# A change to a kernel

A Trainium2 kernel in raw Bass. Each change is traced through the code before it is run; then its result is given, and at the end why.

## The inputs

The reference program's inputs, by name, type and shape:

~~~text
x: float32 [8, 56, 256]
ctx_2048: float32 [8, 1500, 256]
mask_Bx1xSxS2_ff0: float32 [8, 1, 56, 1500]
mask_BxS2_bf1: bool [8, 1500]
mask_BxS2_ik0: int32 [8, 1500]
L0_xattn_Wq: float32 [256, 256]
L0_xattn_bq: float32 [256]
L0_xattn_Wk: float32 [256, 64]
L0_xattn_bk: float32 [64]
L0_xattn_Wv: float32 [256, 64]
L0_xattn_bv: float32 [64]
L0_xattn_Wo: float32 [256, 256]
L0_xattn_bo: float32 [256]
L0_xattn_gamma: float32 [256]
L0_xattn_beta: float32 [256]
L1_xattn_Wq: float32 [256, 256]
L1_xattn_Wk: float32 [256, 256]
L1_xattn_Wv: float32 [256, 256]
L1_xattn_Wo: float32 [256, 256]
L1_xattn_ln_gamma: float32 [256]
L1_xattn_ln_beta: float32 [256]
L1_xattn_gate: float32 [1]
L2_xattn_q_w: float32 [256, 256]
L2_xattn_q_b: float32 [256]
L2_xattn_kv_w: float32 [256, 512]
L2_xattn_kv_b: float32 [512]
L2_xattn_out_w: float32 [256, 256]
L2_xattn_out_b: float32 [256]
L2_xattn_postnorm_w: float32 [256]
L2_xattn_mlp_w1: float32 [256, 1024]
L2_xattn_mlp_b1: float32 [1024]
L2_xattn_mlp_w2: float32 [1024, 256]
L2_xattn_mlp_b2: float32 [256]
L3_xattn_ln1_w: float32 [256]
L3_xattn_ln1_b: float32 [256]
L3_xattn_q_w: float32 [256, 256]
L3_xattn_q_b: float32 [256]
L3_xattn_k_w: float32 [256, 256]
L3_xattn_k_b: float32 [256]
L3_xattn_v_w: float32 [256, 256]
L3_xattn_v_b: float32 [256]
L3_xattn_cproj_w: float32 [256, 256]
L3_xattn_cproj_b: float32 [256]
L3_xattn_ln2_w: float32 [256]
L3_xattn_ln2_b: float32 [256]
L3_xattn_fc_w: float32 [256, 1024]
L3_xattn_fc_b: float32 [1024]
L3_xattn_proj_w: float32 [1024, 256]
L3_xattn_proj_b: float32 [256]
~~~

## The kernel

This version passes the check below. Parts that the changes do not touch are left out, as marked.

~~~python
from contextlib import ExitStack
import concourse.bass as bass
from concourse import mybir
F32 = mybir.dt.float32
F32R = mybir.dt.float32r
BF16 = mybir.dt.bfloat16
U8 = mybir.dt.uint8
I32 = mybir.dt.int32
ALU = mybir.AluOpType
ACT = mybir.ActivationFunctionType
AX = mybir.AxisListType
NB = 8
LQ = 56
LK = 1500
D = 256
KT = D // 128
NT = -(-LK // 128)
LKP = NT * 128
LAST = LK - (NT - 1) * 128
PAIR = 2 * LQ
GW = 8 * LQ
# ... lines 22 to 30 left out
KVCOLS = 1664
VP = {}
for _name, _n in (("bk0", 1), ("bk2", 2), ("bk3", 2), ("bq0", 4), ("bq2", 2), ("bq3", 2), ("g1", 2), ("b1", 2),
                  ("pw", 2), ("ln1w", 2), ("ln1b", 2), ("ln2w", 2), ("ln2b", 2), ("mb2", 8), ("mb3", 8),
                  ("hm", 8), ("hm0", 8), ("e56", LQ), ("ident", 128)):
    VP[_name] = (sum(n for _, n in VP.values()), _n)
VPW = sum(n for _, n in VP.values())
RP = {n: i for i, n in enumerate(("bv0", "bo0", "g0", "be0", "bv2", "ob2", "b22", "bv3", "cb3", "b23", "bv1"))}
RPN = 10
def units(layer):
    if layer != 2:
        return ((0, 500), (500, 500), (1000, 500))
    return ((0, 390), (390, 390), (780, 388), (1168, 388))
# ... lines 44 to 49 stand in the diff
    return ("p", *use)
def keys_of(layer):
    return [project("k", layer, g, c) for g in range(KV[layer] // 128) for c in range(len(KCHUNKS))]
def values_of(layer):
    return [project("v", layer, j) for j in range(NT // 2)]
def mixed(layer, room):
    keys, values = keys_of(layer), values_of(layer)
    return [(keys if c == "k" else values).pop(0) for c in "".join(room)] + keys + values
# ... lines 58 to 60 left out
def fill(steps, work, room):
    assert len(steps) == len(room) and sum(room) == len(work), (len(steps), len(room), sum(room), len(work))
    out, done = [], 0
    for s, n in zip(steps, room):
        out += [s] + work[done:done + n]
        done += n
    return out
def score_steps(layer, group):
# ... lines 69 to 85 stand in the diff
    n = len(work) - before - after
    room = [n * (i + 1) // len(units) - n * i // len(units) for i in range(len(units))]
    return (fill(units, work[:n], room) + work[n:n + before] + [("m", layer, 0)] + work[n + before:])
def batch_order():
    def chain(*names):
        return [("c", int(n[0]), n[1:]) for n in names]
    o = attend_steps(0)
    work = chunk_of_layer1(1) + chunk_of_layer1(2)
    o += fill(chain("0ot", "0norm_a", "0norm_b", "0ont", "0o", "1xt", "1q"), work[:9], C0)
    o += first_scores(1, work[9:], 1, 1) + attend_steps(1)
    work, n = mixed(2, C1), len("".join(C1))
    o += fill(chain("1ot", "1norm", "1ont", "1o", "2xt", "2q", "2lat"), work[:n], [len(r) for r in C1])
    o += first_scores(2, work[n:], 1, 1) + attend_steps(2)
# ... lines 99 to 110 stand in the diff
            + [project("v0", j) for j in range(2)] + units + chunk_of_layer1(0)[:4] + [("m", 0, 0)]
            + chunk_of_layer1(0)[4:])
C0 = (1, 1, 1, 1, 3, 1, 1)
C1 = ("v", "k", "", "k", "v", "kk", "kk")
# ... lines 115 to 117 left out
def fused_attention_kernel(nc, ctx, x, mask0, mask_bool, mask_int, w_kv, w_f, w_mlp, vecs, rows, out):
    with ExitStack() as es:
        def sb(name, shape, dt=F32):
            return es.enter_context(nc.sbuf_tensor(name, shape, dt))
        def pb(name, shape):
            return es.enter_context(nc.psum_tensor(name, shape, F32))
        score = pb("score", [128, 4, 512])
        accum = pb("accum", [128, 512])
        chain = pb("chain", [128, 512])
        proj = pb("proj", [128, 2, 512])
        raw = sb("raw", [128, NT, D])
# ... lines 129 to 132 left out
        k0_hi = sb("k0_hi", [128, LK], F32R)
        k0_lo = sb("k0_lo", [128, LK], F32R)
        k_hi = sb("k_hi", [128, 2, LK + LQ], F32R)
        k_lo = sb("k_lo", [128, 2, LK + LQ], F32R)
        v0 = sb("v0", [128, NT, 8, 9])
        v = sb("v", [128, NT + 1, 16, 17])
        NPR = 4
        probs = sb("probs", [128, NPR, GW])
        q0_hi = sb("q0_hi", [128, 4 * GW], F32R)
        q_x = sb("q_x", [128, 4 * GW], F32R)
        rawmask = sb("rawmask", [128, LK])
        mask_row = sb("mask_row", [33, LK], BF16)
        mask_b = sb("mask_b", [128, LK], BF16)
        mask_i = sb("mask_i", [128, LK + LQ], BF16)
        key_bias = sb("key_bias", [128, 2, NT + 1])
# ... lines 148 to 164 left out
        xt_hi, xt_lo = a_hi[:, :, 0:LQ], a_lo[:, :, 0:LQ]
        hid, hu, ot, qs = probs[:, 0], probs[:, 1], probs[:, 2], probs[:, 2, 0:4 * LQ]
        ql = sb("ql", [128, 4 * LQ])
        qh = sb("qh", [128, 4 * LQ], F32R)
# ... lines 169 to 176 stand in the diff
        rec = sb("rec", [LQ, 16])
        half_pow = sb("half_pow", [128, NT])
        cst = sb("cst", [128, NT, 6])
        cmv = sb("cmv", [128, NT, 2])
        cvar = sb("cvar", [128, NT])
        crs = sb("crs", [128, NT])
        cshift = sb("cshift", [128, NT])
        def vec(name, n=None, p0=0, p1=128):
            a, w = VP[name]
            return vp[p0:p1, a:a + w] if n is None else vp[p0:p1, a + n:a + n + 1]
        def row(name):
            return rp[:, RP[name] * D:(RP[name] + 1) * D]
        ident = vec("ident")
# ... lines 190 to 198 left out
        turn = sems(
            "ctx_loaded", "x_loaded", "mask_loaded", "mlp_loaded", "max_moved", "out_stored",
            "proj_ready", "proj_hi", "proj_free0", "proj_free1",
            "unit_ready", "unit_read", "max_ready", "max_turned", "max_rows",
# ... lines 203 to 216 stand in the diff
        unscaled = raw[:, 4:8, :].rearrange("p (k t) d -> p k (t d)", k=KT)
        with nc.Block() as block:
            @block.sync
            def _(sp):
                sp.dma_start(wmlp[:, 0:KT * KVCOLS], w_kv).then_inc(setup_loaded, 16)
                sp.dma_start(vp[:, :], vecs).then_inc(setup_loaded, 16)
                sp.dma_start(rp[:, 0:RPN * D], rows[0:1, 0:RPN * D].broadcast_to([LQ, RPN * D])).then_inc(setup_loaded, 16)
                sp.dma_start(gate[:, :], rows[0:1, RPN * D:RPN * D + 1].broadcast_to([LQ, 1])).then_inc(setup_loaded, 16)
                sp.dma_start(wf[:, :, :, :].rearrange("p a k n -> p (a k n)"), w_f).then_inc(setup_loaded, 16)
                sp.wait_ge(setup_mem, 6)
                sp.dma_start(k0_hi[120:121, :].bitcast(F32), one_row).then_inc(setup_row, 16)
                sp.dma_start(k0_lo[121:122, :].bitcast(F32), one_row).then_inc(setup_row, 16)
                sp.wait_ge(setup_row, 32)
# ... lines 230 to 236 stand in the diff
                for n, (tile, value) in enumerate(fills):
                    nc.gpsimd.memset(tile, value).then_inc(setup_mem, 1)
                    pool.wait_ge(setup_mem, n + 1)
            @block.scalar
            def _(act):
# ... lines 242 to 244 left out
            def _(dve):
                nc.vector.memset(accum[:, :], 0.0).then_inc(setup_split, 1)
                dve.wait_ge(setup_loaded, 80)
                src = wmlp[:, 0:KT * KVCOLS].rearrange("p (k n) -> p k n", k=KT)
                scaled = raw[:, 0:4, :].rearrange("p (k t) d -> p k (t d)", k=KT)
                for k in range(KT):
                    nc.vector.tensor_scalar(scaled[:, k, :], src[:, k, 128:640], vec("g1", k), None,
                                            ALU.mult).then_inc(setup_split, 1)
                dve.wait_ge(setup_split, 3)
                for k in range(KT):
                    nc.vector.tensor_copy(unscaled[:, k, :], src[:, k, 128:640]).then_inc(setup_split, 1)
                dve.wait_ge(setup_split, 5)
                for k in range(KT):
                    nc.vector.tensor_copy(src[:, k, 128:640], scaled[:, k, :]).then_inc(setup_split, 1)
                dve.wait_ge(setup_split, 7)
                nc.vector.tensor_copy(wkv_hi[:, :, :], src).then_inc(setup_split, 1)
# ... lines 261 to 263 left out
                for k in range(KT):
                    nc.vector.tensor_copy(xt[:, k, :], vec("b1", k).broadcast_to([128, LQ])).then_inc(setup_split, 1)
                e0, _ = VP["e56"]
# ... lines 267 to 270 left out
                nc.vector.tensor_copy(bk1[:, :], chain[:, 0:2]).then_inc(setup_fold, 1)
                nc.vector.tensor_copy(row("bv1"), chain[0:LQ, 256:512]).then_inc(setup_fold, 1)
            @block.tensor
            def _(pe):
                pe.wait_ge(setup_split, 12)
                w = unscaled
                for g in range(2):
                    for k in range(KT):
                        mm = nc.tensor.matmul(chain[:, g:g + 1], w[:, k, g * 128:(g + 1) * 128],
                                              vec("b1", k), start=(k == 0), stop=(k == KT - 1))
                mm.then_inc(setup_pe, 1)
                for k in range(KT):
                    mm = nc.tensor.matmul(chain[0:LQ, 256:512], xt[:, k, :], w[:, k, 256:512],
                                          start=(k == 0), stop=(k == KT - 1))
                mm.then_inc(setup_pe, 1)
        def turn_block(order, batch, ahead):
            looped = batch is not None
            uses, use_no = [s for s in order if s[0] == "p"], {}
            for n, s in enumerate(uses):
                use_no[s] = n
            chain_steps = [s for s in order if s[0] == "c"]
            out_before = {s: n for n, s in enumerate(chain_steps)}
            pe_before = {s: sum(t[2] in ON_PE for t in chain_steps[:n]) for n, s in enumerate(chain_steps)}
            unit_steps = [s for s in order if s[0] == "s"]
            unit_no = {s: n for n, s in enumerate(unit_steps)}
            layers = range(4) if looped else ()
            steps_of = [GROUPS[l] * len(key_tiles(l)) for l in range(4)]
# ... lines 298 to 304 stand in the diff
            def slot_mates(s):
                n = unit_no[s]
                return [m for u, m in unit_no.items() if m < n and (u[2] < 4) == (s[2] < 4)
                        and (n - m) % (4 if s[2] < 4 else 2) == 0]
            def max_before(s):
                before = [m for m in max_steps if order.index(m) < order.index(s)]
                return before[-1] if before else None
            def units_out_before(s):
                return sum(t[0] == "s" for t in order[:order.index(s)])
            def steps_out_before(s):
                return sum(t[0] == "c" for t in order[:order.index(s)])
# ... lines 316 to 318 left out
            def k_bias(l, g):
                return bk1[:, g:g + 1] if l == 1 else vec("bk%d" % l, g)
            with nc.Block() as block:
                @block.sync
                def _(sp):
                    def move_max(g):
                        sp.wait_ge(max_rows, rows_no[("m", 0, g)])
# ... lines 326 to 329 left out
                    sp.dma_start(rawmask[64:64 + LQ, :], mask0[ahead]).then_inc(mask_loaded, 16)
                    sp.dma_start(rawmask[0:1, :].bitcast(I32), mask_int[ahead]).then_inc(mask_loaded, 16)
                    sp.dma_start(rawmask[32:33, 0:LK // 4].bitcast(U8), mask_bool[ahead]).then_inc(mask_loaded, 16)
# ... lines 333 to 337 left out
                    sp.dma_start(raw[:, 0:NT - 1, :],
                                 ctx[ahead][0:128 * (NT - 1), :].rearrange("(t p) d -> p t d", p=128))\
                        .then_inc(ctx_loaded, 16)
                    sp.dma_start(raw[0:LAST, NT - 1, :], ctx[ahead][128 * (NT - 1):LK, :]).then_inc(ctx_loaded, 16)
# ... lines 342 to 351 left out
                def _(pool):
# ... lines 353 to 356 left out
                    for s in order:
                        if s[0] == "q0" or s[0] == "c" and s[2] == "q":
                            l = 0 if s[0] == "q0" else s[1]
                            pool.wait_ge(q_ready, q_no[l])
                            if l == 0:
                                hm = vec("hm0", None, 0, 64).unsqueeze(2).broadcast_to([64, 8, 4 * LQ])
                                src = ql[0:64, :].unsqueeze(1).broadcast_to([64, 8, 4 * LQ])
                                nc.gpsimd.tensor_tensor(q_x[0:64, :].rearrange("p (h c) -> p h c", h=8), src, hm,
                                                        ALU.mult).then_inc(qlo_ready, 1)
                            else:
                                for g in range(2):
                                    hm = vec("hm").unsqueeze(2).broadcast_to([128, 8, LQ])
                                    src = ql[:, g * LQ:(g + 1) * LQ].unsqueeze(1).broadcast_to([128, 8, LQ])
                                    ins = nc.gpsimd.tensor_tensor(
                                        q_x[:, (2 + g) * GW:(3 + g) * GW].rearrange("p (h q) -> p h q", h=8),
                                        src, hm, ALU.mult)
                                ins.then_inc(qlo_ready, 1)
                            pool.wait_ge(qlo_ready, q_no[l])
                        if s[0] == "c" and s[1:] in ((0, "o"), (2, "o"), (3, "o")):
# ... lines 376 to 382 stand in the diff
                            nc.gpsimd.partition_broadcast(mask_b[:, 0:LK], mask_row[32:33, :]).then_inc(mask_wide, 1)
                            pool.wait_ge(mask_wide, 1)
                            nc.gpsimd.partition_broadcast(mask_i[:, 0:LK], mask_row[0:1, :]).then_inc(mask_wide, 1)
                            pool.wait_ge(mask_wide, 2)
                        if s[0] == "stats":
                            rstd(ln_no, crs[:, :], cvar[:, :], half_pow[:, :])
                        if s[0] == "ln":
                            pool.wait_ge(proj_ready, use_no[("p", "ct", NT // 2 - 1)] + 1)
                            pool.wait_ge(shift_ready, 1)
                            for t in range(NT):
                                ins = nc.gpsimd.tensor_scalar(raw[:, t, :], raw[:, t, :], crs[:, t:t + 1],
                                                              cshift[:, t:t + 1], ALU.mult, ALU.add)
                            ins.then_inc(norm_done, 1)
                @block.scalar
                def _(act):
                    def evacuate_hi(s):
# ... lines 399 to 402 left out
                        if kind in ("ct", "at"):
                            src = proj[:, b, :].rearrange("p (t k c) -> p t k c", t=2, k=KT)
# ... lines 405 to 408 left out
                            nc.scalar.activation(dst.rearrange("p k (t c) -> p t k c", t=2), src, ACT.Copy)\
                                .then_inc(proj_hi, 1)
                        elif kind == "k":
                            l, g, c = s[2:]
                            k, w = KCHUNKS[c]
                            if l == 0:
                                nc.scalar.activation(rawmask[64:128, k:k + w], proj[64:128, b, 0:w], ACT.Copy)
                                nc.scalar.activation(k0_hi[0:64, k:k + w], proj[0:64, b, 0:w], ACT.Identity,
                                                     bias=vec("bk0", 0, 0, 64)).then_inc(proj_hi, 1)
                            else:
                                nc.scalar.activation(k_hi[:, g, k:k + w], proj[:, b, 0:w], ACT.Identity,
                                                     bias=k_bias(l, g)).then_inc(proj_hi, 1)
                        elif kind == "v0":
                            j = s[2]
                            nc.scalar.activation(v0[:, 6 * j:6 * j + 6, :, 0:8],
                                                 proj[:, b, 0:384].rearrange("p (t h d) -> p t h d", t=6, h=8),
                                                 ACT.Copy).then_inc(proj_free[b], 1)
                        else:
                            j = s[3]
                            nc.scalar.activation(v[:, 2 * j:2 * j + 2, :, 0:16],
                                                 proj[:, b, :].rearrange("p (t h d) -> p t h d", t=2, h=16),
                                                 ACT.Copy).then_inc(proj_free[b], 1)
                    tanh_no = 0
                    for s in order:
                        if s[0] == "p":
                            evacuate_hi(s)
                        elif s[0] == "t":
# ... lines 436 to 447 stand in the diff
                            nc.scalar.activation(hu[:, :], hu[:, :], ACT.Tanh, scale=GELU_S).then_inc(act_out, 1)
                @block.vector
                def _(dve):
                    linked = [0]
                    def link(ins):
                        linked[0] += 1
                        ins.then_inc(dve_link, 1)
                        dve.wait_ge(dve_link, linked[0])
                    tt, ts, stt, cp = (nc.vector.tensor_tensor, nc.vector.tensor_scalar,
                                       nc.vector.scalar_tensor_tensor, nc.vector.tensor_copy)
                    def evacuate_lo(s):
# ... lines 459 to 462 left out
                        dve.wait_ge(proj_hi, sum(u[1] not in ("v", "v0") for u in uses[:n]) + 1)
                        if kind in ("ct", "at"):
                            src = proj[:, b, :].rearrange("p (t k c) -> p k t c", t=2, k=KT)
# ... lines 466 to 472 left out
                        else:
# ... lines 474 to 479 left out
                            else:
                                stt(k_lo[:, g, k:k + w], proj[:, b, 0:w], k_bias(l, g),
                                    k_hi[:, g, k:k + w].bitcast(F32), ALU.add, ALU.subtract)\
                                    .then_inc(proj_free[b], 1)
                    def unit_max(s):
                        _, l, p, h = s
# ... lines 486 to 488 left out
                        src = slot(s)[0:PAIR, 0:w]
                        if l == 0:
                            ins = nc.vector.tensor_reduce(row_max[:, p, h:h + 1], src, AX.X, ALU.max)
                        else:
                            m = mask_i if l == 2 else mask_b
                            ins = nc.vector.tensor_tensor_reduce(src, src, m[0:PAIR, k:k + w], 1.0, -3.0e38,
                                                                 ALU.add, ALU.max, row_max[:, p, h:h + 1])
                        ins.then_inc(unit_read, 1)
                    def max_to_rows(s):
                        _, l, g = s
# ... lines 499 to 517 stand in the diff
                        else:
                            link(nc.vector.tensor_tensor_reduce(hid[0:LQ, 0:D], src, src, 1.0, 0.0, ALU.mult, ALU.add,
                                                                st[:, 7:8]))
                            ts(st[:, 8:9], st[:, 7:8], 1.0 / D, 1e-6, ALU.mult, ALU.add).then_inc(var_ready, 1)
                        dve.wait_ge(rstd_ready, n)
                    def spread_queries(l, src, scaled):
                        p, n = (64, 4) if l == 0 else (128, 2)
                        w = n * LQ
                        if l == 1:
                            link(ts(scaled[:, 0:w], src[:, 0:w], SCALE[l], None, ALU.mult))
                        else:
                            for g in range(n):
                                ins = ts(scaled[0:p, g * LQ:(g + 1) * LQ], src[0:p, g * LQ:(g + 1) * LQ],
                                         vec("bq%d" % l, g, 0, p), SCALE[l], ALU.add, ALU.mult)
                            link(ins)
                        link(cp(qh[0:p, 0:w], scaled[0:p, 0:w]))
# ... lines 534 to 546 left out
                    def chain_step(s):
                        _, l, name = s
# ... lines 549 to 553 left out
                        if name == "ot":
                            dve.wait_ge(pv_done, steps_before[l + 1])
# ... lines 556 to 595 left out
                        elif name == "yt":
                            src = chain[:, 0:KT * LQ].rearrange("p (k q) -> p k q", k=KT)
# ... lines 598 to 603 left out
                        elif name == "up":
# ... lines 605 to 608 left out
                            stt(hu[:, :], hu[:, :], 1.0, hid[:, :], ALU.add, ALU.mult).then_inc(act_in, 1)
# ... lines 610 to 615 left out
                        elif name == "xt":
                            src = chain[:, 0:KT * LQ].rearrange("p (k q) -> p k q", k=KT)
# ... lines 618 to 640 left out
                    def before(s):
                        _, l, name = s
                        if name == "xt":
                            if l in (2, 3):
                                if out_before[s]:
                                    dve.wait_ge(chain_out, out_before[s])
                                ins = tt(xres[:, :], xcur[:, :], row("ob2" if l == 2 else "cb3"), ALU.add)
                                if l == 3:
                                    stats(xcur[:, :], norm_no[(3, "pre")], True)
                                    ts(ya[:, :], xcur[:, :], st[:, 6:7], st[:, 9:10], ALU.subtract, ALU.mult)\
                                        .then_inc(ln1_ready, 1)
                    for s in order:
                        if s[0] == "p":
                            evacuate_lo(s)
                        elif s[0] == "s":
# ... lines 656 to 661 stand in the diff
                            dve.wait_ge(q0_pe, 1)
                            cp(xt_next[:, :, :], score[:, 2, 0:KT * LQ].rearrange("p (k q) -> p k q", k=KT))\
                                .then_inc(q0_out, 1)
                        elif s[0] == "q0":
                            dve.wait_ge(q0_pe, 2)
                            spread_queries(0, score[:, 3], q0s).then_inc(q0_out, 1)
# ... lines 668 to 678 stand in the diff
                               ALU.mult).then_inc(mask_ready, 1)
                        elif s[0] == "bias":
                            dve.wait_ge(bias_ready, 1)
                            if looped:
                                dve.wait_ge(exp_done, steps_before[4])
                            for m in range(2):
                                src = (score[:, 0], chain)[m]
# ... lines 686 to 696 stand in the diff
                            ts(cvar[:, :], cmv[:, :, 1], 1e-5, None, ALU.add).then_inc(var_ready, 1)
                        elif s[0] == "ln":
                            dve.wait_ge(rstd_ready, ln_no)
                            stt(cshift[:, :], cmv[:, :, 0], -1.0, crs[:, :], ALU.mult, ALU.mult)\
                                .then_inc(shift_ready, 1)
                @block.tensor
                def _(pe):
                    mm = nc.tensor.matmul
                    def mm3(o, lh, ll, rh, rl, first=True, last=True):
                        mm(o, lh, rh, start=first, stop=False)
                        mm(o, ll, rh, start=False, stop=False)
                        return mm(o, lh, rl, start=False, stop=last)
                    def project_use(s):
# ... lines 710 to 713 left out
                        if kind in ("ct", "at"):
                            if kind == "ct":
                                pe.wait_ge(ctx_loaded, 32)
                            elif s[2] == 0:
                                pe.wait_ge(norm_done, 1)
# ... lines 719 to 723 left out
                        elif kind == "k":
# ... lines 725 to 730 left out
                            else:
                                sh, sl, at = ctx_hi, ctx_lo, k0
                                if l == 0:
                                    wait_lo(("p", "ct", NT // 2 - 1))
# ... lines 735 to 738 left out
                        elif kind == "v0":
                            if s[2] == 0:
                                wait_lo(("p", "k", 0, 0, 2))
                            for i in range(6):
                                k, kn = key_tiles(0)[6 * s[2] + i]
# ... lines 744 to 766 left out
                    def score_unit(s):
                        _, l, p, h = s
                        bank = slot(s)
                        if p == 0 and h == 0:
                            if l:
                                pe.wait_ge(exp_done, steps_before[l])
                                pe.wait_ge(chain_out, out_before[("c", l, "q")] + 1)
                                if l == 2:
                                    pe.wait_ge(chain_out, out_before[("c", 2, "lat")] + 1)
                                wait_lo(("p", "k", l, 0, 2))
# ... lines 777 to 782 stand in the diff
                            if use:
                                wait_lo(use)
                        if slot_mates(s):
                            pe.wait_ge(unit_read, slot_mates(s)[-1] + 1)
                        c, w = units(l)[h]
                        o = bank[0:PAIR, 0:w]
                        if l == 0:
                            q = q0_hi[0:120, p * PAIR:(p + 1) * PAIR]
                            mm(o, q, k0_hi[0:120, c:c + w], start=True, stop=False)
                            ins = mm(o, q, k0_lo[0:120, c:c + w], start=False, stop=True)
                        else:
                            ins = mm(o, q_x[:, p * PAIR:(p + 1) * PAIR], k_hi[:, p // 4, c:c + w],
                                     start=True, stop=True)
                        ins.then_inc(unit_ready, 1)
                    def turn_max(s):
                        _, l, g = s
                        pe.wait_ge(max_ready, max_no[s])
# ... lines 800 to 823 stand in the diff
                            mm(o, k0_hi[0:122, k:k + kn], q, start=True, stop=False)
                            mm(o, k0_lo[0:122, k:k + kn], q, start=False, stop=False)
# ... lines 826 to 834 stand in the diff
                        kn = key_tiles(l)[t][1]
                        if opened[0] != l:
                            opened[:] = l, set()
                            if l:
                                wait_lo(("p", "v", l, NT // 2 - 1))
                        pe.wait_ge(exp_done, j + 1)
                        parts, hd, vt = (4, 8, v0) if l == 0 else (8, 16, v)
                        w = GW // parts
                        for i in range(parts):
                            n = g * parts + i
                            h = n // 2 if l == 0 else n
                            quad, c = n % 4, (n // 4) * w
                            ins = mm(accum[32 * quad:32 * quad + hd + 1, c:c + w], vt[0:kn, t, h, :],
                                     probs[0:kn, j % NPR, i * w:(i + 1) * w],
                                     start=quad not in opened[1], stop=(t == len(key_tiles(l)) - 1),
                                     skip_group_check=True)
                            opened[1].add(quad)
                        ins.then_inc(pv_done, 1)
                    lagging = [s[1:] for s in order if s[0] == "t"]
                    def chain_part(s):
                        _, l, name = s
                        if name not in ON_PE:
                            return
                        if name == "xt":
                            if l == 3:
                                pe.wait_ge(ln1_ready, 1)
                        if out_before[s]:
                            pe.wait_ge(chain_out, out_before[s])
# ... lines 863 to 869 stand in the diff
                                ins = nc.tensor.transpose(chain[0:LQ, c * 128:(c + 1) * 128],
                                                          ot[:, (base + c) * LQ:(base + c + 1) * LQ], ident)
                        elif name in ("xt", "ont", "yt"):
                            src = xcur if name == "xt" and l != 3 else ya
                            for k in range(KT):
                                ins = nc.tensor.transpose(chain[:, k * LQ:(k + 1) * LQ],
                                                          src[:, k * 128:(k + 1) * 128], ident[0:LQ, 0:LQ])
                        elif name == "o":
                            for k in range(KT):
                                ins = mm(chain[0:LQ, 0:D], xt[:, k, :], wo[l][:, k, :], start=(k == 0),
                                         stop=(k == KT - 1))
                        elif name == "q":
                            for g in range(2):
                                for k in range(KT):
                                    ins = mm(chain[:, g * LQ:(g + 1) * LQ], wq[l][:, k, g * 128:(g + 1) * 128],
# ... lines 885 to 896 left out
                        elif name == "up":
                            pe.wait_ge(mlp_loaded, 16 if l == 2 else 32)
                            for t in range(8):
                                for k in range(KT):
                                    ins = mm(chain[:, t * LQ:(t + 1) * LQ], up_w[:, k, t * 128:(t + 1) * 128],
                                             xt[:, k, :], start=(k == 0), stop=(k == KT - 1))
                        elif name == "down":
                            for t in range(8):
                                ins = mm(chain[0:LQ, 0:D], hid[:, t * LQ:(t + 1) * LQ], down_w[:, t, :],
                                         start=(t == 0), stop=(t == 7))
                        ins.then_inc(chain_pe, 1)
                    for s in order:
# ... lines 909 to 911 left out
                            score_unit(s)
                        elif s[0] == "m":
                            turn_max(s)
# ... lines 915 to 924 stand in the diff
                        elif s[0] == "xt0":
                            pe.wait_ge(x_loaded, 16)
                            for k in range(KT):
                                ins = nc.tensor.transpose(score[:, 2, k * LQ:(k + 1) * LQ],
                                                          x_next[:, k * 128:(k + 1) * 128], ident[0:LQ, 0:LQ])
                            ins.then_inc(q0_pe, 1)
                        elif s[0] == "q0":
                            pe.wait_ge(q0_out, 1)
                            for g in range(4):
                                for k in range(KT):
                                    ins = mm(score[0:64, 3, g * LQ:(g + 1) * LQ], wq[0][:, k, g * 64:(g + 1) * 64],
                                             xt_next[:, k, :], start=(k == 0), stop=(k == KT - 1))
                            ins.then_inc(q0_pe, 1)
                        elif s[0] == "bias":
                            if chain_steps and looped:
                                pe.wait_ge(chain_out, steps_out_before(s))
                                pe.wait_ge(exp_done, steps_before[4])
# ... lines 942 to 999 left out
~~~

## The check

Each version is built for the chip and then run in the instruction-level simulator with its race detector on. The run must end, and the outputs must be finite and agree with the reference within bounds. A version can fail by a data race, a semaphore race, a deadlock, NaN or inf, wrong values, a read of memory that it has not written, or a refusal by the build. The simulator fills memory that was never written with NaN and refuses most reads of bytes that still belong to an earlier tile.

## Change 1, to the kernel above

~~~diff
--- before.py
+++ after.py
@@ -44,6 +44,7 @@
 def key_tiles(layer):
     t = [(128 * i, 128) for i in range(NT - 1)] + [(128 * (NT - 1), LAST)]
     return t + [(LK, LQ)] if layer == 2 else t
+LAG = (2, 3, 3, 3)
 BEFORE_MAX = (6, 3, 3, 3)
 KCHUNKS = ((0, 512), (512, 512), (1024, LK - 1024))
 def project(*use):
@@ -69,17 +70,20 @@
     return [("s", layer, p, h) for p in range(4 * group, 4 * group + 4) for h in range(len(units(layer)))]
 def attend_steps(layer):
     out = []
+    others = {(0, 3, 2): [("mask_row",)], (3, 1, 0): [("wide",)], (3, 1, 10): [("stats",)]}
+    for t in range(NT // 2):
+        others[2, 1, 2 + t], others[3, 1, 2 + t] = [("stat", t)], [("stat", NT // 2 + t)]
     for g in range(GROUPS[layer]):
         ahead = score_steps(layer, g + 1) if g + 1 < GROUPS[layer] else []
         nt = len(key_tiles(layer))
         span = nt - BEFORE_MAX[layer]
         for t in range(nt):
             out.append(("t", layer, g, t))
+            out += others.get((layer, g, t), [])
             if t < span:
                 out += ahead[len(ahead) * t // span:len(ahead) * (t + 1) // span]
             if ahead and t == span:
                 out.append(("m", layer, g + 1))
-                out += [("mask",), ("stats",)] if layer == 3 else []
     return out + [("te", layer)]
 def first_scores(layer, work, before, after):
     units = score_steps(layer, 0)
@@ -99,12 +103,13 @@
     work, n = mixed(3, C2), len("".join(C2))
     o += fill(chain("2ot", "2norm", "2ont", "2o", "2yt", "2up", "2down", "3xt", "3q"), work[:n],
               [len(r) for r in C2])
-    o += first_scores(3, work[n:], 1, 1) + attend_steps(3)
+    o += [("mask0",)] + first_scores(3, work[n:], 1, 1) + attend_steps(3)
     c = chain("3ot", "3norm", "3ont", "3o", "3yt", "3up", "3down")
     return o + fill([c[0], ("bias",), c[1], ("xt0",), ("q0",)] + c[2:], next_batch(), C3)
 def first_order():
     work = next_batch()
-    return [("mask",), ("stats",), ("bias",), ("xt0",), ("q0",)] + work
+    return ([("mask_row",), ("mask0",), ("wide",)] + [("stat", t) for t in range(NT)]
+            + [("stats",), ("bias",), ("xt0",), ("q0",)] + work)
 def next_batch():
     units = score_steps(0, 0)
     return ([project("ct", j) for j in range(NT // 2)] + [("ln",)] + [project("k", 0, 0, c) for c in range(3)]
@@ -169,8 +174,7 @@
         row_max = sb("row_max", [PAIR, 16, 4])
         neg_max = sb("neg_max", [PAIR, 16])
         mx0_hi, mx0_lo = sb("mx0_hi", [4, 4, PAIR], F32R), sb("mx0_lo", [4, 4, PAIR], F32R)
-        diag_max = q0_hi[0:4, 0:8 * PAIR]
-        ones4 = sb("ones4", [4, 128], F32R)
+        neg_wide = sb("neg_wide", [128, 2, GW])
         one_row = rawmask[0:1, :]
         one_bf = sb("one_bf", [33, 1], BF16)
         st = sb("st", [LQ, 16])
@@ -203,14 +207,14 @@
             "step_ready", "exp_done", "pv_done",
             "chain_pe", "chain_out", "dve_link", "var_ready", "rstd_ready", "act_in", "act_out",
             "q_ready", "qlo_ready", "mask_ready", "mask_wide", "bias_ready", "bias_done",
-            "stats_ready", "shift_ready", "norm_done", "mask0_done", "ln1_ready", "q0_pe", "q0_out")
+            "stats_ready", "shift_ready", "norm_done", "mask0_hi", "mask0_done", "ln1_ready", "q0_pe", "q0_out", "wide_ready", "centred")
         (ctx_loaded, x_loaded, mask_loaded, mlp_loaded, max_moved, out_stored,
          proj_ready, proj_hi, proj_free0, proj_free1,
          unit_ready, unit_read, max_ready, max_turned, max_rows,
          step_ready, exp_done, pv_done,
          chain_pe, chain_out, dve_link, var_ready, rstd_ready, act_in, act_out,
          q_ready, qlo_ready, mask_ready, mask_wide, bias_ready, bias_done,
-         stats_ready, shift_ready, norm_done, mask0_done, ln1_ready, q0_pe, q0_out) = turn
+         stats_ready, shift_ready, norm_done, mask0_hi, mask0_done, ln1_ready, q0_pe, q0_out, wide_ready, centred) = turn
         turn_sems = range(turn[0].num, turn[-1].num + 1)
         assert len(turn_sems) == len(turn)
         proj_free = (proj_free0, proj_free1)
@@ -230,7 +234,7 @@
             @block.gpsimd
             def _(pool):
                 fills = [(k0_hi[96:128, :].bitcast(F32), 0.0), (k0_lo[96:128, :].bitcast(F32), 0.0), (one_row, 1.0),
-                         (ones4[:, :].bitcast(F32), 1.0), (one_bf[:, :], 1.0), (half_pow[:, :], -0.5),
+                         (one_bf[:, :], 1.0), (half_pow[:, :], -0.5),
                          (raw[:, NT - 1, :], 0.0),
                          (v0[:, :, :, :], 1.0), (v[:, :, :, :], 1.0),
                          (mask_i[:, LK:LK + LQ], 0.0), (key_bias[:, :, :], 0.0)]
@@ -298,7 +302,8 @@
             steps_before = [sum(steps_of[:l]) for l in range(5)]
             max_steps = [s for s in order if s[0] == "m"]
             max_no = {s: n + 1 for n, s in enumerate(max_steps)}
-            rows_no = {s: sum(1 + (r[1] == 0) for r in max_steps[:n + 1]) for n, s in enumerate(max_steps)}
+            rows_no = {s: sum(2 for r in max_steps[:n + 1] if r[1] == 0) for n, s in enumerate(max_steps)}
+            wide_no = {s: sum(r[1] > 0 for r in max_steps[:n + 1]) for n, s in enumerate(max_steps)}
             def slot(s):
                 n = unit_no[s]
                 return score[:, n % 4] if s[2] < 4 else proj[:, n % 2]
@@ -376,7 +381,13 @@
                             rstd(norm_no[s[1:]], st[:, 9:10], st[:, 8:9], half_pow[0:LQ, 0:1])
                         if s[0] == "c" and s[1:] == (3, "xt"):
                             rstd(norm_no[(3, "pre")], st[:, 9:10], st[:, 8:9], half_pow[0:LQ, 0:1])
-                        if s[0] == "mask":
+                        if s[0] == "mask0":
+                            pool.wait_ge(mask0_hi, 1)
+                            nc.gpsimd.tensor_tensor(k0_lo[64:64 + LQ, :], rawmask[64:64 + LQ, :],
+                                                    k0_hi[64:64 + LQ, :].bitcast(F32), ALU.subtract)\
+                                .then_inc(mask0_done, 1)
+                            pool.wait_ge(mask0_done, 1)
+                        if s[0] == "wide":
                             pool.wait_ge(mask_ready, 2)
                             if looped:
                                 pool.wait_ge(unit_read, units_out_before(s))
@@ -436,12 +447,24 @@
                             _, l, g, t = s
                             j = steps_before[l] + g * len(key_tiles(l)) + t
                             kt = key_tiles(l)[t][1]
-                            act.wait_ge(step_ready, j + 1)
-                            if j >= NPR:
-                                act.wait_ge(pv_done, j - NPR + 1)
-                            bias = 0.0 if l == 0 else key_bias[0:kt, int(l == 2), t:t + 1]
-                            nc.scalar.activation(probs[0:kt, j % NPR, :], score[0:kt, j % 4, 0:GW], ACT.Exp,
-                                                 bias=bias).then_inc(exp_done, 1)
+                            if l == 0:
+                                act.wait_ge(step_ready, j + 1)
+                            if l == 0:
+                                if j >= NPR:
+                                    act.wait_ge(pv_done, j - NPR + 1)
+                                nc.scalar.activation(probs[0:kt, j % NPR, :], score[0:kt, j % 4, 0:GW], ACT.Exp)\
+                                    .then_inc(exp_done, 1)
+                            else:
+                                act.wait_ge(centred, j - steps_before[1] + 1)
+                                nc.scalar.activation(probs[0:kt, j % NPR, :], probs[0:kt, j % NPR, :], ACT.Exp,
+                                                     bias=key_bias[0:kt, int(l == 2), t:t + 1]).then_inc(exp_done, 1)
+                        elif s[0] == "m" and s[1]:
+                            act.wait_ge(max_turned, max_no[s])
+                            nc.scalar.activation(neg_wide[:, s[2], :], chain[:, 0:GW], ACT.Copy).then_inc(wide_ready, 1)
+                        elif s[0] == "mask0":
+                            act.wait_ge(mask_loaded, 48)
+                            nc.scalar.activation(k0_hi[64:64 + LQ, :], rawmask[64:64 + LQ, :], ACT.Copy)\
+                                .then_inc(mask0_hi, 1)
                         elif s[0] == "c" and s[2] == "up":
                             tanh_no += 1
                             act.wait_ge(act_in, tanh_no)
@@ -499,19 +522,24 @@
                         dve.wait_ge(unit_read, units_out_before(s))
                         nc.vector.tensor_reduce(neg_max[:, 4 * g:4 * g + 4], row_max[:, 4 * g:4 * g + 4, 0:len(units(l))], AX.X,
                                                 ALU.max, negate=True).then_inc(max_ready, 1)
-                        dve.wait_ge(max_turned, max_no[s])
                         if l == 0:
+                            dve.wait_ge(max_turned, max_no[s])
                             cp(mx0_hi[:, g, :], chain[0:4, 0:PAIR]).then_inc(max_rows, 1)
                             dve.wait_ge(max_rows, rows_no[s] - 1)
                             tt(mx0_lo[:, g, :], chain[0:4, 0:PAIR], mx0_hi[:, g, :].bitcast(F32), ALU.subtract)\
                                 .then_inc(max_rows, 1)
-                        else:
-                            tt(diag_max[:, g * GW:(g + 1) * GW].rearrange("p (h c) -> p h c", h=4),
-                               chain[0:4, 0:PAIR].unsqueeze(1).broadcast_to([4, 4, PAIR]),
-                               vec("ident", None, 0, 4)[:, 0:4].unsqueeze(2).broadcast_to([4, 4, PAIR]),
-                               ALU.mult).then_inc(max_rows, 1)
-                    def stats(src, n, centred):
-                        if centred:
+                    def subtract_max(s):
+                        _, l, g, t = s
+                        j = steps_before[l] + g * len(key_tiles(l)) + t
+                        kn = key_tiles(l)[t][1]
+                        if t == 0:
+                            dve.wait_ge(wide_ready, wide_no[("m", l, g)])
+                        dve.wait_ge(step_ready, j + 1)
+                        dve.wait_ge(pv_done, j - NPR + 1)
+                        tt(probs[0:kn, j % NPR, :], score[0:kn, j % 4, 0:GW], neg_wide[0:kn, g, :], ALU.add)\
+                            .then_inc(centred, 1)
+                    def stats(src, n, mean):
+                        if mean:
                             link(nc.vector.bn_stats(st[:, 0:6], src))
                             link(nc.vector.bn_aggr(st[:, 6:8], st[:, 0:6]))
                             ts(st[:, 8:9], st[:, 7:8], 1e-6 if n == 1 else 1e-5, None, ALU.add).then_inc(var_ready, 1)
@@ -656,6 +684,8 @@
                             unit_max(s)
                         elif s[0] == "m":
                             max_to_rows(s)
+                        elif s[0] == "t" and s[1]:
+                            subtract_max(s)
                         elif s[0] == "xt0":
                             dve.wait_ge(x_loaded, 16)
                             tt(xres0[:, :], x_next[:, :], row("bo0"), ALU.add)
@@ -668,11 +698,8 @@
                         elif s[0] == "c":
                             before(s)
                             chain_step(s)
-                        elif s[0] == "mask":
+                        elif s[0] == "mask_row":
                             dve.wait_ge(mask_loaded, 48)
-                            link(cp(k0_hi[64:64 + LQ, :], rawmask[64:64 + LQ, :]))
-                            tt(k0_lo[64:64 + LQ, :], rawmask[64:64 + LQ, :], k0_hi[64:64 + LQ, :].bitcast(F32),
-                               ALU.subtract).then_inc(mask0_done, 1)
                             ts(mask_row[0:1, :], rawmask[0:1, :].bitcast(I32), 0, NEG, ALU.is_equal, ALU.mult)\
                                 .then_inc(mask_ready, 1)
                             ts(mask_row[32:33, :], rawmask[32:33, 0:LK // 4].bitcast(U8), 0, NEG, ALU.is_equal,
@@ -686,11 +713,14 @@
                                 cp(key_bias[:, m, 0:NT - 1], src[:, 0:NT - 1])
                                 ins = cp(key_bias[0:LAST, m, NT - 1:NT], src[0:LAST, NT - 1:NT])
                             ins.then_inc(bias_done, 1)
+                        elif s[0] == "stat":
+                            t = s[1]
+                            if t == 0:
+                                dve.wait_ge(ctx_loaded, 32)
+                            stat = nc.vector.bn_stats(cst[:, t, :], raw[:, t, :])
+                            if t == NT - 1:
+                                link(stat)
                         elif s[0] == "stats":
-                            dve.wait_ge(ctx_loaded, 32)
-                            for t in range(NT):
-                                ins = nc.vector.bn_stats(cst[:, t, :], raw[:, t, :])
-                            link(ins)
                             for t in range(NT):
                                 ins = nc.vector.bn_aggr(cmv[:, t, :], cst[:, t, :])
                             link(ins)
@@ -777,6 +807,7 @@
                             else:
                                 pe.wait_ge(bias_done, 1)
                                 pe.wait_ge(q0_out, 2)
+                                pe.wait_ge(mask0_done, 1)
                                 wait_lo(("p", "k", 0, 0, 2))
                         elif p == 4 and h == 0:
                             use = last_use_before(s)
@@ -800,24 +831,37 @@
                         if chain_steps and steps_out_before(s):
                             pe.wait_ge(chain_out, steps_out_before(s))
                         if max_no[s] > 1:
-                            pe.wait_ge(max_rows, rows_no[max_steps[max_no[s] - 2]])
-                        nc.tensor.transpose(chain[0:4, 0:PAIR], neg_max[:, 4 * g:4 * g + 4], ident[0:PAIR, 0:PAIR])\
-                            .then_inc(max_turned, 1)
+                            wait_max_out(max_steps[max_no[s] - 2])
+                        if l == 0:
+                            nc.tensor.transpose(chain[0:4, 0:PAIR], neg_max[:, 4 * g:4 * g + 4], ident[0:PAIR, 0:PAIR])\
+                                .then_inc(max_turned, 1)
+                        else:
+                            for p in range(4):
+                                ins = mm(chain[:, p * PAIR:(p + 1) * PAIR],
+                                         neg_max[:, 4 * g + p:4 * g + p + 1].broadcast_to([PAIR, 128]),
+                                         ident[0:PAIR, 0:PAIR], start=True, stop=True)
+                            ins.then_inc(max_turned, 1)
+                    def wait_max_out(m):
+                        if m[1] == 0:
+                            pe.wait_ge(max_rows, rows_no[m])
+                        else:
+                            pe.wait_ge(wide_ready, wide_no[m])
                     opened = [None, set()]
                     def scores_t(l, g, t):
                         j = steps_before[l] + g * len(key_tiles(l)) + t
                         k, kn = key_tiles(l)[t]
                         if t == 0:
-                            if l:
-                                pe.wait_ge(max_rows, rows_no[("m", l, g)])
-                            elif g:
+                            if l == 0 and g:
                                 pe.wait_ge(max_moved, 32 * g)
                         if l and g == 0 and t == 0:
                             pe.wait_ge(qlo_ready, q_no[l])
                             pe.wait_ge(unit_read, units_out_before(("m", l, 0)))
                             pe.wait_ge(chain_out, out_before[("c", l - 1, "ot")] + 1)
                         if j - steps_before[l] >= 4:
-                            pe.wait_ge(exp_done, j - 3)
+                            if l:
+                                pe.wait_ge(centred, j - 3 - steps_before[1])
+                            else:
+                                pe.wait_ge(exp_done, j - 3)
                         o = score[0:kn, j % 4, 0:GW]
                         if l == 0:
                             q = q0_hi[0:122, g * GW:(g + 1) * GW]
@@ -826,9 +870,8 @@
                             ins = mm(o, k0_hi[0:64, k:k + kn], q_x[0:64, g * GW:(g + 1) * GW],
                                      start=False, stop=True)
                         else:
-                            mm3(o, k_hi[:, g, k:k + kn], k_lo[:, g, k:k + kn],
-                                q_x[:, g * GW:(g + 1) * GW], q_x[:, (2 + g) * GW:(3 + g) * GW], True, False)
-                            ins = mm(o, ones4[:, 0:kn], diag_max[:, g * GW:(g + 1) * GW], start=False, stop=True)
+                            ins = mm3(o, k_hi[:, g, k:k + kn], k_lo[:, g, k:k + kn],
+                                      q_x[:, g * GW:(g + 1) * GW], q_x[:, (2 + g) * GW:(3 + g) * GW])
                         ins.then_inc(step_ready, 1)
                     def values(l, g, t):
                         j = steps_before[l] + g * len(key_tiles(l)) + t
@@ -863,7 +906,7 @@
                         if s == ("c", 3, "norm"):
                             pe.wait_ge(bias_done, 1)
                         if l == 3 and max_before(s):
-                            pe.wait_ge(max_rows, rows_no[max_before(s)])
+                            wait_max_out(max_before(s))
                         if name in ("norm", "norm_a", "norm_b"):
                             base = 4 if name == "norm_b" else 0
                             for c in range(4):
@@ -915,10 +958,11 @@
                         elif s[0] == "t":
                             scores_t(*s[1:])
                             n = lagging.index(s[1:])
-                            if n >= 2 and lagging[n - 2][0] == s[1]:
-                                values(*lagging[n - 2])
+                            lag = LAG[s[1]]
+                            if n >= lag and lagging[n - lag][0] == s[1]:
+                                values(*lagging[n - lag])
                         elif s[0] == "te":
-                            for step in [t for t in lagging if t[0] == s[1]][-2:]:
+                            for step in [t for t in lagging if t[0] == s[1]][-LAG[s[1]]:]:
                                 values(*step)
                         elif s[0] == "c":
                             chain_part(s)
~~~

### Trace

1. The diff, hunk by hunk.
 - `LAG = (2, 3, 3, 3)` sets how far values trail scores on PE.
 - `attend_steps` gains `others`: `mask_row` at (0,3,2), `stat` in layers 2 and 3, `wide` at (3,1,0), `stats` at (3,1,10).
 - `batch_order` and `first_order` gain `mask0` and the new step names.
 - Buffers: `neg_wide` [128,2,448] is added; `ones4` and the `diag_max` alias go.
 - Semaphores `mask0_hi`, `wide_ready` and `centred` are added; one setup fill goes.
 - `rows_no` is recounted and `wide_no` is added.
 - Pool: `mask0` writes `k0_lo[64:120]`; the broadcasts run under `wide`.
 - ACT: exp runs in place on `probs` for l>0; it copies `chain` to `neg_wide` and `rawmask` to `k0_hi`.
 - DVE: `max_to_rows` is shortened; `subtract_max` is new; `mask_row` and `stat` are split out.
 - PE: `mask0_done` wait, matmuls that broadcast the max, `wait_max_out`, `centred` wait, `mm3` closing its own group, new lag.

2. Setup fills. `sp.wait_ge(setup_mem, 6)` met six fills: k0_hi, k0_lo, one_row, ones4, one_bf, half_pow. Without ones4 the sixth is `raw[:, NT - 1, :]`. The DMAs behind the wait touch k0_hi, k0_lo and one_row, which are fills one to three. The fill of raw tile 11 is disjoint from DVE's setup use of tiles 0 to 7. Closed.

3. The broadcast maximum. `neg_max[:, 4 * g + p:4 * g + p + 1].broadcast_to([PAIR, 128])` is lhsT [112,128] and ident is rhs [112,112]. Output [128,112] has column c equal to neg_max[c] on every partition. Four outputs fill columns 0 to 447 of one bank, under 512. Each `start=True` clears bits, not data, over the whole bank (the Trainium skill, PSUM page). No group stays open, so the earlier columns survive. Both operands are fp32 in SBUF, and the partition dimension is ordinary. The order p*112+c matches the score columns, eight heads of 56 per group, which is what `diag_max` encoded.

4. Counts at m. In the looped block the m steps are (0,1),(0,2),(0,3),(1,0),(1,1),(2,0),(2,1),(3,0),(3,1),(0,0). `rows_no` gives 2,4,6, stays at 6 through layers 1 to 3, then 8. DVE increments `max_rows` twice only for l=0, and its inner wait is 1,3,5,7. `wide_no` runs 1 to 6, and ACT increments once per m with `s[1]`. `max_turned` gets one increment per m in both branches. At m(1,0), `wait_max_out` waits rows 6; at m(0,0) it waits wide 6. All agree.

5. Could `neg_max` be overwritten before PE reads it, now that DVE no longer waits `max_turned` for l>0? m(2,0) rewrites columns 0:4 read at m(1,0). In between DVE ran `dve.wait_ge(wide_ready, wide_no[("m", l, g)])` for (1,0), which follows ACT's wait on `max_turned`. Closed. `neg_wide[:, 0]` is rewritten by ACT at m(2,0). ACT has by then waited `centred` for every layer-1 step, so DVE's reads are done.

6. Could `chain` be overwritten while ACT copies it? After m(1,1) the next use is layer 1's chain. Its `ot` waits `pv_done` for the whole layer, which needs exp, `centred` and `wide_ready`. Layer 3 calls `wait_max_out` besides. `bias` waits `exp_done, steps_before[4]`. Ordered.

7. The ring, layer 1, steps_before[1]=48. j=48: DVE waits `step_ready` 49 and `pv_done` 45, writes slot 0, and `centred` becomes 1; ACT waits 48-48+1=1. j=52: PE waits `centred` 52-3-48=1, so score bank 0 has been read. DVE then waits `pv_done` 49, the values of j=48, which PE issues at step 51 (lag 3). That values call waits `exp_done` 49, fed by `centred` 1. Each wait points at an earlier order position, or at the same one in the order PE, DVE, ACT. The last steps, j=69 to 71, get their values in `te` through `[-LAG[s[1]]:]`, three of them. With lag 3 and NPR 4 there is no cycle.

8. Mid-group interleave: could DVE stall at a `t` while PE needs `unit_read`? PE's unit waits concern slot mates read earlier in DVE's order. PE at m waits `max_ready`, and DVE reaches it after t steps whose scores PE has issued. ACT at m waits `max_turned` after exps that PE's earlier values needed. No loop.

9. `probs` aliases `hid`, `hu` and `ot`. DVE's first write per layer waits `step_ready`, an event PE produces after all its earlier reads of those slots. ACT's Tanh on `hu` precedes the DVE and PE work that leads to that score. Closed. The new `tt` has one PSUM input (score) and one SBUF input, so the one-PSUM-input limit (the Trainium skill, PSUM page) holds.

10. `mask_row` at (0,3,2) waits `mask_loaded` 48. The three rawmask DMAs stand behind the definition of `move_max`, whose two moves plausibly occupy the omitted lines; those lines are not printed. Its target `mask_row` is next read by `wide` and `bias`, both later; reads for the current batch ended in the previous block. `wide` at (3,1,0) comes after every layer-3 unit and waits `unit_read`.

11. `stat`: layer 2 gives t=0..5 at key tiles 2..7, layer 3 gives 6..11. `stats` at tile 10 follows. Only t=11 is linked, as the last of an in-order DVE sequence, and `bn_aggr` comes after that wait. The SP wait before the ctx DMA is omitted; the raw reads of the `at` uses precede layer 1, so data by (2,1,2) is feasible.

12. `mask0`. ACT writes `k0_hi[64:120]` after waiting `step_ready` for all layer-0 steps, so PE's old reads are over. Pool waits `mask0_hi`, reads `rawmask[64:120]` and writes `k0_lo`. An fp32r Pool output already occurs with `q_x`. PE waits `mask0_done` 1 before layer-0 units.

13. Suspicion: ACT later writes `rawmask[64:128, k:k + w]` at the layer-0 `k` use. Is Pool's read before it? PE's k waits for `ct` 5 through DVE, and DVE meets Pool's `rstd_ready` only at `ln`, after `ct`. The printed waits alone therefore do not order the two. The semaphore `mask0_done` existed before, and no printed line of the old kernel waited on it, so its old waiter, if there was one, sits in omitted lines. `evacuate_hi` has such lines, and an ACT wait there would guard exactly this write. It cannot be confirmed; it remains a possible race.

14. Space: `neg_wide` adds 3584 bytes and `ones4` frees 512, net 3072 per partition. The total cannot be formed from the printed allocations.

15. Weighing. No certain fault was found. The riskiest new access is the `probs` write by DVE, closed by `dve.wait_ge(pv_done, j - NPR + 1)` and `act.wait_ge(centred, ...)`. The leftover doubt is the race of step 13, then space. The forecast is a pass.

Verdict before the run: it passes the check (chance of passing: 73 in 100).

### Result

The version failed with a data race.

~~~text
RaceCondition: Single-core race (core 0)
WRITE(rawmask) without proper synchronization with prior op READ(rawmask) which is Pool instruction #16, but this WRITE is only synchronized with Pool instructions through #14.
Prior Instruction I-150 :  PL TensorTensor wait:S[mask0_hi]>=1 out=[dt.float32r@k0_lo_set+96000:[[1500, 56], [1, 1500]]] in=[dt.float32@rawmask_set+96000:[[1500, 56], [1, 1500]], dt.float32@k0_hi_set+96000:[[1500, 56], [1, 1500]]] op=AluOpType.subtract  update:S[mask0_done]++1
Current Instruction I-194 : ACT Activation wait:S[proj_ready]>=7 out=[dt.float32@rawmask_set+96000:[[1500, 64], [1, 512]]] in=[dt.float32@proj_set+65536:[[1024, 64], [1, 512]], 0, 1, 0] func=ActivationFunctionType.Copy 
~~~

## Trying a fix

Step 13 found this. I-150 is Pool's `mask0` subtract reading `rawmask[64:120]`; I-194 is ACT's Copy of key chunk 0 onto partitions 64 to 127. After `proj_ready` 7, ACT is ordered only through Pool #14, not #16. ACT itself must wait for `mask0_done`; PE's later wait cannot protect this write.

~~~diff
--- before.py
+++ after.py
@@ -424,4 +424,5 @@
                             k, w = KCHUNKS[c]
                             if l == 0:
+                                act.wait_ge(mask0_done, 1)
                                 nc.scalar.activation(rawmask[64:128, k:k + w], proj[64:128, b, 0:w], ACT.Copy)
                                 nc.scalar.activation(k0_hi[0:64, k:k + w], proj[0:64, b, 0:w], ACT.Identity,
~~~

Pool raises `mask0_done` once per block, on the subtract that reads `rawmask`, so the wait orders all three key chunks after it. Pool needs only `mask0_hi`, which ACT raises at `mask0`, ahead of the layer-0 keys in both orders, so no cycle appears. No storage is added. The remaining risk is a later fault that this stop hid, in the looped block or behind left-out waits; a pass is likelier. Chance of passing: 82 in 100.

The patched version passed the check.

The run confirms the repair in the simulator; the patched version was not run on a chip. The wait cures the fault and keeps Pool's subtraction. Its repeats at the second and third chunk add no order. "ACT itself must wait" is too strong: a PE wait ahead of the first layer-0 key projection would also do. "Pool needs only `mask0_hi`" omits Pool's own earlier steps, which come first.

## Why change 1 failed

Engines run in parallel, and unsynchronised access to the same memory is a real hazard (the Trainium skill, architecture overview). Before the change DVE did this read ahead of its `ct` evacuations, and PE's `wait_lo(("p", "ct", NT // 2 - 1))` put the layer-0 keys, and so ACT's write, behind it. A late Pool read on a chip would put projected values less `k0_hi` into `k0_lo` in place of mask residue.

The trace in hindsight. Step 13 found the exact pair and wrote that the printed waits "do not order the two", then let it go: it left room for an omitted ACT wait on `mask0_done` in `evacuate_hi`, because that semaphore had no printed waiter in the old kernel. Its words that DVE meets `rstd_ready` "only at `ln`" fit `first_order`, where six `ct` uses and then key chunk 0 give the reported `proj_ready` 7. In `batch_order` Pool also runs an `rstd` at `(3, "o")`, after `mask0`, so they are too broad there. Step 15 then called this a leftover doubt and forecast a pass. In the old kernel DVE itself did both mask copies, so an old wait need not have been on ACT, and the diff adds `pe.wait_ge(mask0_done, 1)` but no ACT wait beside the rawmask write. That the reader moved to Pool, with ACT's write unchanged in the diff, deserved more weight.

Steps 6 and 10 closed on partial or plausible grounds; the message neither confirms nor refutes them, and the patched version passed the check.

To carry over. When a read of a reused buffer moves to another engine, find the wait that makes each later writer of that buffer follow the new reader's completion; a wait on PE for the same semaphore does not order a write on ACT unless that write in turn waits for PE work behind it.
